# A change to a kernel

A Trainium2 kernel in raw Bass. Each change is traced through the code before it is run; then its result is given, and at the end why.

## The inputs

The reference program's inputs, by name, type and shape:

~~~text
x: float32 [12500, 256]
src: int32 [200000]
dst: int32 [200000]
L0_gnn_W_neigh: float32 [256, 256]
L0_gnn_W_self: float32 [256, 256]
L0_gnn_b_self: float32 [256]
L1_gnn_W0: float32 [256, 256]
L1_gnn_al0: float32 [4, 64]
L1_gnn_ar0: float32 [4, 64]
L1_gnn_b0: float32 [256]
L1_gnn_W1: float32 [256, 256]
L1_gnn_al1: float32 [4, 64]
L1_gnn_ar1: float32 [4, 64]
L1_gnn_b1: float32 [256]
~~~

## The kernel

This version passes the check below. Parts that the changes do not touch are left out, as marked.

~~~python
from contextlib import ExitStack
import concourse.bass as bass
from concourse import mybir
F32 = mybir.dt.float32
I32 = mybir.dt.int32
ACT = mybir.ActivationFunctionType
ALU = mybir.AluOpType
AX = mybir.AxisListType
P = 128
NODES, D, EDGES = 12500, 256, 200000
HEADS, HD = 4, 64
NT = -(-NODES // P)
# ... lines 13 to 26 left out
AW = HEADS * (HD + 1)
ROW = AW + 2 * HEADS
ACC_TILES = NT + 2
GROUP, HALF = 14, 7
NG = NT // GROUP
# ... lines 32 to 38 left out
def gnn_kernel(nc, x, src, dst, w_neigh, w_self, b_self,
               w0, al0, ar0, b0, w1, al1, ar1, b1, out):
    ctx = ExitStack()
    with ctx:
# ... lines 43 to 61 left out
        h0_tab = dram("h0_tab", (NPAD, D))
        z_tab = dram("z_tab", (NPAD, ROW))
        x1_tab = dram("x1_tab", (NPAD, D))
        hin_tab = dram("hin_tab", (NPAD, D))
# ... lines 66 to 71 left out
        acc = sb("acc", [P, ACC_TILES * AW])
# ... lines 73 to 83 left out
        before = sb("before", [P, P])
# ... lines 85 to 91 left out
        wsT = sb("wsT", [P, 2, D])
        wnT = sb("wnT", [P, 2, D])
        wz = [sb(f"wz{i}", [P, 2, D + 2 * HEADS]) for i in range(2)]
        attn = [sb(f"attn{i}", [P, 2, 2 * HEADS]) for i in range(2)]
        bias = [sb(f"bias{i}", [P, D]) for i in range(3)]
        soft = sb("soft", [P, 2 * SLOTS * D + D + 256])
# ... lines 98 to 129 left out
        self_x = soft[:, 0:SLOTS * D].rearrange("p (s d) -> p s d", s=SLOTS)
        self_h = soft[:, SLOTS * D:2 * SLOTS * D].rearrange("p (s d) -> p s d", s=SLOTS)
        self_hT = soft[:, 2 * SLOTS * D:2 * SLOTS * D + D]
        flat = slots[:, :, :, :].rearrange("p a b c -> p (a b c)")
        H = HALF * D
        in_a = flat[:, 0:2 * H].rearrange("p (s t d) -> p s t d", s=2, t=HALF)
        in_b = flat[:, 2 * H:4 * H].rearrange("p (s t d) -> p s t d", s=2, t=HALF)
        z_out = flat[:, 4 * H:4 * H + 2 * HALF * ROW].rearrange("p (s t d) -> p s t d", s=2, t=HALF)
        hot = onehot[:, :, :, :].rearrange("p a b c -> p (a b c)")
        lhs = hot[:, 0:1024].rearrange("p (s c) -> p s c", s=2)
        tmp_a = hot[:, 1024:1536].rearrange("p (s c) -> p s c", s=2)
        tmp_b = hot[:, 1536:2048].rearrange("p (s c) -> p s c", s=2)
        accf = acc[:, :]
        def loop(eng, start, end):
            return nc.Fori(start, end, engines=bass.OrderedEngineSet([eng.engine]), hint_back_edge=True)
        def acc_cols(tile, lo, n):
            return accf[:, bass.ds(tile * AW + lo, n)]
# ... lines 147 to 158 left out
        raw = [in_a[:, i, :, :].rearrange("p t d -> p (t d)")[:, 0:2 * D]
               .rearrange("p (c d) -> p c d", c=2) for i in range(2)]
        wT = in_b[:, 0, :, :].rearrange("p t d -> p (t d)")[:, 0:2 * D].rearrange("p (c d) -> p c d", c=2)
        lane_i = in_b[:, 1, 0, :].bitcast(I32)
        with nc.Block() as block:
# ... lines 164 to 182 left out
            def _(sp):
                n = 0
                for w, to in ((w_self, raw[0]), (w_neigh, raw[1]),
                              (w0, wz[0][:, :, 0:D]), (w1, wz[1][:, :, 0:D])):
                    sp.dma_start(to, w.rearrange("(c p) d -> p c d", p=P)).then_inc(s_wload, 16)
                    n += 16
                for i, b in enumerate((b_self, b0, b1)):
                    sp.dma_start(bias[i][:, :], b.unsqueeze(0).broadcast_to([P, D])).then_inc(s_wload, 16)
                    n += 16
                sp.wait_ge(s_wzero, 2)
                with nc.allow_non_contiguous_dma(reason="columns of the attention vectors, once"):
                    for i, pairs in enumerate(((al0, ar0), (al1, ar1))):
                        for j, a in enumerate(pairs):
                            for h in range(HEADS):
                                lo = (h % 2) * HD
                                c = j * HEADS + h
                                sp.dma_start(attn[i][lo:lo + HD, h // 2, c:c + 1],
# ... lines 200 to 207 left out
        with nc.Block() as block:
            @block.vector
            def _(dve):
                sq = ident[0:ROWS, 0:ROWS]
                nc.vector.tensor_reduce(out=tile_mask[:, :], in_=sq.rearrange("p (h t) -> p t h", h=HEADS),
                                        axis=AX.X, op=ALU.add)
                nc.vector.tensor_reduce(out=head_mask[:, :], in_=sq.rearrange("p (h t) -> p h t", h=HEADS),
                                        axis=AX.X, op=ALU.add)
# ... lines 216 to 219 left out
                for n, (kind, _, to) in enumerate(jobs):
# ... lines 221 to 223 left out
                    view = (to if kind == "T" else wT)[:, :, :]
                    nc.vector.tensor_copy(view.rearrange("p c d -> p (c d)"), ps_x[:, :]).then_inc(s_wc, 1)
                    if kind == "Z":
                        dve.wait_ge(s_wv, to + 1)
                        nc.vector.tensor_copy(wz[to][:, :, D:D + 2 * HEADS],
                                              ps_w[:, 0:16].rearrange("p (c a) -> p c a", c=2)).then_inc(s_mk, 1)
            @block.tensor
            def _(pe):
                for n, (kind, w, to) in enumerate(jobs):
                    if n:
                        pe.wait_ge(s_wc, n)
                    for a in range(2):
                        for b in range(2):
                            last = nc.tensor.transpose(ps_x[:, b * D + a * P:b * D + a * P + P],
                                                       w[:, a, b * P:b * P + P], ident[:, :])
                    last.then_inc(s_wt, 1)
                    if kind == "Z":
                        pe.wait_ge(s_wc, n + 1)
                        if to:
                            pe.wait_ge(s_mk, to)
                        for a in range(2):
                            for b in range(2):
                                last = nc.tensor.matmul(ps_w[:, a * 8:a * 8 + 8], wT[:, b, a * P:a * P + P],
                                                        attn[to][:, b, :], start=(b == 0), stop=(b == 1))
                        last.then_inc(s_wv, 1)
        cols = [0]
        def edge_buf(n, dt=F32):
            v = accf[0:NCH, cols[0]:cols[0] + n]
# ... lines 252 to 272 left out
        zero_view = accf[:, 16384:16384 + EPAD * HEADS // P]
        with nc.Block() as block:
# ... lines 275 to 283 left out
            def _(sp):
                sp.wait_ge(s_pad, 5)
                rows = bass.AP(tensor=dst.tensor, offset=CE - 1, ap=[[CE, whole - 1], [1, CE + 2]])
# ... lines 287 to 293 left out
                with nc.allow_non_contiguous_dma(reason="an edge per quad, once"):
                    sp.dma_start(d_last[0:whole, :], bass.AP(tensor=dst.tensor, offset=QE - 1,
                                                             ap=[[CE, whole], [QE, QUADS]])).then_inc(s_eload, 16)
                    sp.dma_start(d_last[whole:whole + 1, 0:rest // QE],
                                 bass.AP(tensor=dst.tensor, offset=whole * CE + QE - 1,
# ... lines 299 to 302 left out
        with nc.Block() as block:
            @block.vector
            def _(dve):
# ... lines 306 to 318 left out
                V.tensor_scalar(same_f, start_f[:, 0:CE], -1.0, 1.0, ALU.mult, ALU.add)
# ... lines 320 to 330 left out
        with nc.Block() as block:
# ... lines 332 to 364 left out
            def _(dve):
                V = nc.vector
                for j in range(2 * CT):
                    dve.wait_ge(s_eT, j + 1)
                    to, done = ((src_t, s_sT), (negrel, s_dT))[j % 2]
                    V.tensor_copy(to[:, :].rearrange("p (c t) -> p c t", t=CT)[:, :, j // 2],
# ... lines 371 to 380 left out
                V.tensor_scalar(rounds_i[:, :], old[0:1, 0:1], 1.0, None, ALU.add).then_inc(s_sp, 1)
# ... lines 382 to 392 left out
        def half_load(sp, tab, buf, g, half, done, rows_limit):
# ... lines 394 to 399 left out
            else:
                v = tab[bass.ds((g * 2 + half) * HALF * P, HALF * P), :]
                sp.dma_start(buf[:, half, :, :], v.rearrange("(t p) d -> p t d", p=P)).then_inc(done, 16)
        def store_rows(tab, g, half):
            return tab[bass.ds((g * 2 + half) * HALF * P, HALF * P), :].rearrange("(t p) d -> p t d", p=P)
# ... lines 405 to 412 left out
        with nc.Block() as block:
            @block.gpsimd
            def _(pool):
                pool.memset(in_a[:, :, :, :], 0.0).then_inc(s_xz, 1)
                pool.memset(accf, 0.0)
            @block.sync
            def _(sp):
# ... lines 420 to 422 left out
                def store(g, half):
                    sp.wait_ge(s_relu, g * GROUP + half * HALF + HALF)
                    sp.dma_start(store_rows(h0_tab, g, half), in_b[:, half, :, :]).then_inc(s_h0[half], 16)
                load(0, 0)
                load(0, 1)
                with loop(sp, 0, NG - 2) as g:
# ... lines 429 to 440 left out
            def _(dve):
# ... lines 442 to 458 left out
                with loop(dve, 1, NG - 1) as g:
# ... lines 460 to 464 left out
            def _(act):
                def half_relu(g, half, wait_store):
# ... lines 467 to 473 left out
                    for j in range(HALF):
                        nc.scalar.activation(in_b[:, half, j, :], in_a[:, half, j, :], ACT.Relu,
                                             bias=nbias[:, t0 + j:t0 + j + 1],
                                             scale=rstd[:, t0 + j:t0 + j + 1]).then_inc(s_relu, 1)
                for half in range(2):
                    half_relu(0, half, False)
                with loop(act, 1, NG) as g:
# ... lines 481 to 483 left out
        def aggregate(name, table, gat):
            width = ROW if gat else D
            cols_in = AW if gat else D + 1
# ... lines 487 to 507 left out
            with nc.Block() as block:
                @block.vector
                def _(dve):
                    if not gat:
                        nc.vector.memset(slots[:, :, :, D:D + 1], 1.0)
# ... lines 513 to 515 left out
            with nc.Fori(0, rounds) as rnd:
                with nc.Block() as block:
                    @block.sync
                    def _(sp):
                        n0 = sp.snap(rnd * NCH)
                        turn0 = [sp.snap(rnd * u) for u in USES]
                        def self_store(g, k):
                            n = SLOTS * g + k
                            sp.wait_ge(s["self_sum"], n0 + n + 1)
                            sp.dma_start(x1_tab[bass.ds(n * P, P), :], self_x[:, k, :]).then_inc(s["self_stored"][k], 16)
                        def self_load(g, k, peeled, last):
# ... lines 527 to 532 left out
                            else:
                                sp.dma_start(self_x[:, k, :], x[bass.ds(n * P, P), :]).then_inc(s["self_in"][k], 16)
                            sp.dma_start(self_h[:, k, :], h0_tab[bass.ds(n * P, P), :]).then_inc(s["self_in"][k], 16)
                        def load(g, k, peeled, last=False):
# ... lines 537 to 539 left out
                            sp.dma_start(idx[:, k, :], src_t[:, bass.ds(n * CT, CT)]).then_inc(s["idx"][k], 16)
                            if gat:
                                if not peeled:
                                    sp.wait_ge(s["weights"], n0 + n - (SLOTS - 1))
                                sp.dma_start(pen[:, k, :], pen_rows[bass.ds(n, 1), :, :, :]
                                             .rearrange("c h t p -> (c h t) p")).then_inc(s["tables"][k], 16)
                                sp.dma_start(er[:, k, :], er_rows[bass.ds(n, 1), :, :]
                                             .rearrange("c h (t p) -> (c h t) p", p=P)).then_inc(s["tables"][k], 16)
                                sp.dma_start(chain_pen[:, k, :], chain_tab[bass.ds(n, 1), :]
# ... lines 549 to 553 left out
                        with loop(sp, 1, ITER) as g:
# ... lines 555 to 565 left out
                    def _(pool):
                        turn0 = [pool.snap(rnd * u) for u in USES]
                        n0 = pool.snap(rnd * NCH)
                        def gather(g, k, peeled):
# ... lines 570 to 572 left out
                            for q in range(QUADS):
# ... lines 574 to 576 left out
                                for t in range(q * QT, q * QT + QT):
                                    pool.indirect_dma_start(
                                        slots[:, k, t, 0:width], None, table,
                                        bass.IndirectOffsetOnAxis(ap=idx[:, k, t:t + 1], axis=0),
# ... lines 581 to 583 left out
                        with loop(pool, 1, ITER) as g:
# ... lines 585 to 589 left out
                    def _(act):
                        n0 = act.snap(rnd * NCH)
                        def one_hot(g, k, q, free):
# ... lines 593 to 596 left out
                            for t in range(QT):
                                col = n * CT + q * QT + t
                                nc.scalar.activation(onehot[:, b, t, :], lanes[:, :], ACT.Abs,
                                                     bias=negrel[:, bass.ds(col, 1)]).then_inc(s["wz0"], 1)
                            act.wait_ge(s["wz0"], CT * (n0 + n) + q * QT + QT)
                            nc.scalar.activation(onehot[:, b, :, :], onehot[:, b, :, :], ACT.Relu,
                                                 bias=one_c[:, 0:1], scale=-1.0).then_inc(s["onehot"], 1)
                        def weigh(n):
                            act.wait_ge(s["arg"], n + 1)
                            act.wait_ge(s["old_arg"], n + 1)
                            nc.scalar.activation(wrow[:, :], wexp[:, :], ACT.Exp).then_inc(s["weights"], 1)
                        def self_copy(n, first):
# ... lines 609 to 611 left out
                            nc.scalar.activation(self_hT, ps_x[:, 0:D], ACT.Copy).then_inc(s["self_cp"], 1)
# ... lines 613 to 631 left out
                        with loop(act, 1, ITER) as g:
# ... lines 633 to 637 left out
                    def _(pe):
# ... lines 639 to 670 left out
                        def self_products(n, first):
# ... lines 672 to 674 left out
                            for c in range(2):
                                last = T.matmul(ps_w[:, 0:D], self_hT[:, c * P:c * P + P], wsT[:, c, :],
# ... lines 677 to 732 left out
                        with loop(pe, 1, ITER) as g:
# ... lines 734 to 738 left out
                    def _(dve):
# ... lines 740 to 742 left out
                        def add(g, k, q, first):
                            qn = QUADS * (n0 + SLOTS * g + k) + q
                            base = dve.value_load(base_row[0:1, bass.ds(QUADS * (SLOTS * g + k) + q, 1)],
# ... lines 746 to 751 left out
                            to = accf[:, bass.ds(base * AW, 2 * AW)].rearrange("p (w c) -> p w c", w=2)[:, :, 0:cols_in]
                            V.tensor_tensor(to, to, pair[q % 2][:, :, 0:cols_in], ALU.add).then_inc(s["added"], 1)
                        def self_bias(g, k, n):
                            dve.wait_ge(s["self_in"][k], 32 * (turn0[k] + g) + 32)
                            V.tensor_tensor(self_x[:, k, :], self_x[:, k, :], bias[0][:, :],
                                            ALU.add).then_inc(s["self_bias"], 1)
                        def self_sum(k, n):
                            dve.wait_ge(s["self_bias"], n + 1)
                            dve.wait_ge(s["self_mm"], n + 1)
                            V.tensor_tensor(self_x[:, k, :], self_x[:, k, :], ps_w[:, 0:D],
                                            ALU.add).then_inc(s["self_sum"], 1)
                        def scans(k, left, right, out_f, out_b, done_f, done_b):
                            V.tensor_tensor_scan(out_f[:, :], pen[:, k, 0:P], ps_x[0:ROWS, 0:P], left,
                                                 ALU.add, ALU.max).then_inc(s[done_f], 1)
                            V.tensor_tensor_scan(out_b[:, P - 1::-1], pen[:, k, P:0:-1], ps_x[0:ROWS, P - 1::-1], right,
                                                 ALU.add, ALU.max).then_inc(s[done_b], 1)
                        def pack_el(g, k, n):
                            dve.wait_ge(s["rows"][k], 16 * CT * g + 16 * CT)
                            V.tensor_copy(el_cols[:, :].rearrange("p (h t) -> p h t", h=HEADS),
                                          slots[:, k, :, AW:AW + HEADS].rearrange("p t h -> p h t")
# ... lines 772 to 782 left out
                        def carries(k, n, peeled=False):
# ... lines 784 to 787 left out
                            V.tensor_tensor_scan(carry[:, 2 * CT:CT:-1], chain_pen[:, k, 2 * CT - 1:CT - 1:-1],
                                                 ps_c[0:HEADS, 2 * CT - 1:CT - 1:-1], NEG,
                                                 ALU.add, ALU.max).then_inc(s["carry_bwd"], 1)
                            dve.wait_ge(s["carry_old"], n + 1)
                            V.tensor_tensor_scan(carry[:, 1:CT + 1], chain_pen[:, k, 0:CT], ps_c[0:HEADS, 0:CT],
                                                 carry[:, 0:1], ALU.add, ALU.max).then_inc(s["carry_fwd"], 1)
                        def exponents(k, n):
                            dve.wait_ge(s["carry_rows"], n + 1)
                            for side, done in ((0, "in_left"), (1, "in_right")):
                                V.tensor_tensor_reduce(out=scrap[:, side, :], in0=ps_c[0:ROWS, 64 + side * CT:64 + side * CT + CT],
                                                       in1=tile_mask[:, :], scale=1.0, scalar=0.0, op0=ALU.mult,
                                                       op1=ALU.add, accum_out=edge_in[:, side:side + 1]).then_inc(s[done], 1)
                            V.tensor_tensor(logit[:, 0, :], er[:, k, :], ps_x[0:ROWS, 0:P], ALU.add).then_inc(s["e"], 1)
# ... lines 801 to 803 left out
                            V.tensor_tensor(old[:, 0:1], edge_in[:, 0:1], er[:, k, 0:1], ALU.add).then_inc(s["old_e"], 1)
# ... lines 805 to 811 left out
                            V.tensor_tensor(logit[:, 1, :], scan_f[:, :], er[:, k, :], ALU.add).then_inc(s["e_max"], 1)
# ... lines 813 to 821 left out
                        def scale(k, q, n):
                            dve.wait_ge(s["w_cols"], n + 1)
                            v = slots[:, k, q * QT:(q + 1) * QT, 0:AW].rearrange("p t (h d) -> p t h d", h=HEADS)
                            w = ps_w[:, 0:ROWS].rearrange("p (h t) -> p t h", h=HEADS)[:, q * QT:(q + 1) * QT, :]
                            V.tensor_tensor(v, v, w.unsqueeze(3).broadcast_to([P, QT, HEADS, HD + 1]),
# ... lines 827 to 831 left out
                        def rescale_acc(g, k, n, peeled=False):
                            base = dve.value_load(base_row[0:1, bass.ds(QUADS * (SLOTS * g + k), 1)],
                                                  min_val=0, max_val=NT)
                            dve.wait_ge(s["r_cols"], n + 1)
                            V.tensor_scalar(rescale[:, :], ps_d[:, 0:HEADS], 1.0, None, ALU.add).then_inc(s["rescale"], 1)
# ... lines 837 to 839 left out
                            v = accf[:, bass.ds(base * AW, AW)].rearrange("p (h d) -> p h d", h=HEADS)
                            V.tensor_tensor(v, v, rescale[:, :].unsqueeze(2).broadcast_to([P, HEADS, HD + 1]),
                                            ALU.mult).then_inc(s["rescaled"], 1)
                        def chunk(g, k, more=True, first=False):
# ... lines 844 to 848 left out
                            add(g, k, 0, first)
# ... lines 850 to 852 left out
                            add(g, k, 1, first)
# ... lines 854 to 857 left out
                            add(g, k, 2, first)
                            if not gat:
                                self_sum(k, n)
                            if more:
                                scale(k1, 0, n + 1)
                                r_minus_1(n + 1)
                                scale(k1, 1, n + 1)
                            add(g, k, 3, first)
                            if more:
                                scale(k1, 2, n + 1)
                                scale(k1, 3, n + 1)
                                rescale_acc(g1, k1, n + 1)
                        if gat:
# ... lines 871 to 874 left out
                            for q in range(QUADS):
                                scale(0, q, n0)
# ... lines 877 to 880 left out
                        with loop(dve, 1, ITER) as g:
# ... lines 882 to 885 left out
                with nc.Block() as block:
                    @block.vector
                    def _(dve):
# ... lines 889 to 891 left out
                        V.tensor_scalar(lanes[:, :], lanes[:, :], float(WIN), None, ALU.add)
                        V.tensor_copy(row_f, base_row[:, :]).then_inc(b0_, 1)
                        dve.wait_ge(b0_, 3 * rnd + 1)
                        V.tensor_scalar(row_f, row_f, 2.0, float(NT), ALU.add, ALU.min).then_inc(b0_, 1)
# ... lines 896 to 918 left out
        pos_f = tmp_a[:, 0, 0:NT]
        tot_f = tmp_b[:, 0, 0:NT]
        cum_f = tmp_b[:, 1, 0:NT]
        zer_f = tmp_a[:, 1, 0:NT]
        with nc.Block() as block:
            @block.vector
            def _(dve):
# ... lines 926 to 932 left out
                then(V.tensor_copy(deg[:, :], accf.rearrange("p (t c) -> p t c", c=AW)[:, 0:NT, D]))
# ... lines 934 to 937 left out
                then(V.tensor_tensor_scan(cum_f, zer_f, tot_f, 0.0, ALU.add, ALU.add))
                then(V.tensor_tensor(cum_f, cum_f, tot_f, ALU.subtract))
                then(V.tensor_tensor(pos_f, cum_f, ps_x[:, 0:NT], ALU.add))
# ... lines 941 to 958 left out
        with nc.Block() as block:
            @block.sync
            def _(sp):
# ... lines 962 to 971 left out
                with loop(sp, 0, NG - 1) as g:
# ... lines 973 to 980 left out
            def _(dve):
                V = nc.vector
                def mean(g, j, first):
                    if not (first and j < 2):
                        dve.wait_ge(s_tr, g * GROUP + j - 1)
                    V.tensor_scalar(tmp_b[:, j % 2, :], acc_cols(g * GROUP + j, 0, D), deg_inv[:, bass.ds(g * GROUP + j, 1)], None, ALU.mult).then_inc(s_mean, 1)
                def finish(g, j):
# ... lines 988 to 990 left out
                    V.tensor_tensor(v, v, ps_w[:, 0:D] if j % 2 else ps_d[:, 0:D], ALU.add).then_inc(s_x1, 1)
                    dve.wait_ge(s_x1, t + 1)
                    V.bn_stats(stats[:, j, :], v).then_inc(s_st, 1)
                def aggregate_stats(g):
                    dve.wait_ge(s_st, g * GROUP + GROUP)
                    dve.sem_inc(dve_turn, 1)
                    for j in range(GROUP):
                        V.bn_aggr(mvg[:, j, :], stats[:, j, :]).then_inc(s_ag, 1)
                    dve.wait_ge(s_ag, g * GROUP + GROUP)
                    V.tensor_copy(mv[:, bass.ds(g * GROUP, GROUP), :], mvg[:, :, :]).then_inc(s_mv, 1)
                mean(0, 0, True)
                mean(0, 1, True)
                def group(g, first, last=False):
                    for j in range(GROUP):
                        if j == 0 or j == HALF:
                            dve.wait_ge(s_in[j // HALF], 16 * g + 16)
                        if not (last and j >= GROUP - 2):
                            mean(*((g, j + 2) if j + 2 < GROUP else (g + 1, j + 2 - GROUP)), False)
                        finish(g, j)
                    aggregate_stats(g)
                    dve.wait_ge(s_mv, g + 1)
                group(0, True)
                with loop(dve, 1, NG - 1) as g:
                    group(g, False)
                group(NG - 1, False, last=True)
            @block.tensor
            def _(pe):
                T = nc.tensor
                def transposes(g, j, first):
                    t = g * GROUP + j
                    pe.wait_ge(s_mean, t + 1)
                    if not (first and j < 2):
                        pe.wait_ge(s_cp, t - 1)
                    to = pair[j % 2][:, 0, :]
                    for c in range(2):
                        last = T.transpose(to[:, c * P:c * P + P], tmp_b[:, j % 2, c * P:c * P + P], ident[:, :])
                    last.then_inc(s_tr, 1)
                def products(g, j, first):
                    t = g * GROUP + j
                    pe.wait_ge(s_cp, t + 1)
                    if not (first and j < 2):
                        pe.wait_ge(s_x1, t - 1)
                    to = ps_w if j % 2 else ps_d
                    for c in range(2):
                        last = T.matmul(to[:, 0:D], lhs[:, j % 2, c * P:c * P + P], wnT[:, c, :],
                                        start=(c == 0), stop=(c == 1))
                    last.then_inc(s_mm, 1)
                def group(g, first, last=False):
                    for j in range(GROUP):
                        nxt = (g, j + 1) if j + 1 < GROUP else (g + 1, 0)
                        if not (last and j == GROUP - 1):
                            transposes(*nxt, first and j + 1 < GROUP)
                        products(g, j, first)
                transposes(0, 0, True)
                group(0, True)
                with loop(pe, 1, NG - 1) as g:
                    group(g, False)
                group(NG - 1, False, last=True)
            @block.scalar
            def _(act):
                def copies(g, first):
                    for j in range(GROUP):
                        t = g * GROUP + j
                        act.wait_ge(s_tr, t + 1)
                        if not (first and j < 2):
                            act.wait_ge(s_mm, t - 1)
                        nc.scalar.activation(lhs[:, j % 2, 0:D], pair[j % 2][:, 0, 0:D], ACT.Copy).then_inc(s_cp, 1)
                copies(0, True)
                with loop(act, 1, NG) as g:
                    copies(g, False)
        s_sq = sem("s_sq")
        with nc.Block() as block:
            @block.scalar
            def _(act):
                nc.scalar.activation(rstd[:, :], mv[:, :, 1], ACT.Sqrt, bias=eps_c[:, 0:1]).then_inc(s_sq, 1)
            @block.vector
            def _(dve):
                dve.wait_ge(s_sq, 1)
                nc.vector.reciprocal(rstd[:, :], rstd[:, :]).then_inc(s_sq, 1)
                dve.wait_ge(s_sq, 2)
                nc.vector.scalar_tensor_tensor(out=nbias[:, :], in0=mv[:, :, 0], scalar=-1.0, in1=rstd[:, :],
                                               op0=ALU.mult, op1=ALU.mult)
                nc.vector.memset(z_out, 1.0)
# ... lines 1074 to 1080 stand in the diff
            s_hout = [stage_sem(f"node_hout{i}") for i in range(2)]
# ... lines 1082 to 1087 stand in the diff
                return (g, j - 1) if j else (g - 1, GROUP - 1)
            def lhs_copy(eng, g, j, first):
                t = g * GROUP + j
                eng.wait_ge(s["tr"], t + 1)
                if not (first and j < 2):
                    eng.wait_ge(s["mm"], t - 1)
                to, of = lhs[:, j % 2, 0:D], pair[j % 2][:, 0, 0:D]
                (nc.vector.tensor_copy(to, of) if norm else
                 nc.scalar.activation(to, of, ACT.Copy)).then_inc(s["cp"], 1)
            if not norm:
                with nc.Block() as block:
                    @block.vector
                    def _(dve):
                        sums = accf.rearrange("p (t h d) -> p t h d", h=HEADS, d=HD + 1)[:, 0:NT, :, HD]
                        inv = w_inv[:, :].rearrange("p (t h) -> p t h", h=HEADS)
                        nc.vector.tensor_scalar(inv, sums, 1e-30, None, ALU.max).then_inc(s["den"], 1)
                        dve.wait_ge(s["den"], 1)
                        nc.vector.reciprocal(w_inv[:, :], w_inv[:, :])
            with nc.Block() as block:
                @block.sync
                def _(sp):
                    def load(g, half):
                        half_load(sp, x1_tab if norm else hin_tab, in_a, g, half, s_load[half], False)
                    def load_x1(g, half):
                        if final:
                            half_load(sp, x1_tab, in_b, g, half, s_x1l[half], False)
                    def store(g, half, last=False):
# ... lines 1115 to 1122 stand in the diff
                            sp.dma_start(store_rows(hin_tab, g, half), in_b[:, half, :, :]).then_inc(s_hout[half], 16)
                            sp.wait_ge(s["zel"], g * GROUP + half * HALF + HALF)
                            sp.wait_ge(s["z"], g * GROUP + half * HALF + HALF)
                            sp.dma_start(store_rows(z_tab, g, half), z_out[:, half, :, :]).then_inc(s_zout[half], 16)
                        elif not last:
                            sp.dma_start(store_rows(out, g, half), v).then_inc(s_hout[half], 16)
                            load_x1(g + 1, half)
                        elif half == 0:
                            sp.dma_start(store_rows(out, g, half), v).then_inc(s_hout[half], 16)
                        else:
                            full, n = (NT - HALF) * P, (HALF - 1) * P
                            sp.dma_start(out[full:full + n, :].rearrange("(t p) d -> p t d", p=P),
                                         v[:, 0:HALF - 1, :]).then_inc(s_hout[half], 16)
                            sp.dma_start(out[full + n:NODES, :], v[0:LAST_ROWS, HALF - 1, :]).then_inc(s_hout[half], 16)
                    for half in range(2):
                        load(0, half)
                        load_x1(0, half)
                    with loop(sp, 0, NG - 1) as g:
                        for half in range(2):
                            store(g, half)
                    store(NG - 1, 0, last=True)
                    store(NG - 1, 1, last=True)
                    sp.wait_ge(s_hout[0], 16 * NG)
                    sp.wait_ge(s_hout[1], 16 * NG + (16 if final else 0))
                    if not final:
                        sp.wait_ge(s_zout[0], 16 * NG)
                        sp.wait_ge(s_zout[1], 16 * NG)
                @block.scalar
                def _(act):
                    def tile(g, j, first):
                        t = g * GROUP + j
                        if norm:
                            if not first and j % HALF == 0:
                                act.wait_ge(s_hout[j // HALF], 16 * g)
                            if j % HALF == 0:
                                act.wait_ge(s_load[j // HALF], 16 * (g + 1))
# ... lines 1159 to 1167 stand in the diff
                        if not first:
                            act.wait_ge(s_zout[j // HALF], 16 * g)
                        zp = ps_w if j % 2 else ps_d
                        to = z_out[:, j // HALF, j % HALF, 0:AW].rearrange("p (h d) -> p h d", h=HEADS)[:, :, 0:HD]
                        nc.scalar.activation(to, zp[:, 0:D].rearrange("p (h d) -> p h d", h=HEADS),
                                             ACT.Copy).then_inc(s["z"], 1)
                    def group(g, first, last=False, second=False):
                        for j in range(GROUP):
                            if not final:
                                if not norm and not (last and j == GROUP - 1):
                                    lhs_copy(act, *next_tile(g, j), first and j + 1 < GROUP)
                                if not (first and j == 0):
                                    z_copy(*last_tile(g, j), first or (second and j == 0))
                            if not (last and j >= GROUP - ahead):
                                tile(*next_tile(g, j, ahead), first and j + ahead < GROUP)
                    for j in range(ahead):
                        tile(0, j, True)
                    if not norm and not final:
                        lhs_copy(act, 0, 0, True)
                    group(0, True)
                    group(1, False, second=True)
                    with loop(act, 2, NG - 1) as g:
                        group(g, False)
                    group(NG - 1, False, last=True)
                    if not final:
                        z_copy(NG - 1, GROUP - 1, False)
                @block.vector
                def _(dve):
                    V = nc.vector
# ... lines 1197 to 1211 stand in the diff
                        V.tensor_tensor(a, a, in_a[:, j // HALF, j % HALF, :], ALU.add).then_inc(s["res"], 1)
# ... lines 1213 to 1219 stand in the diff
                        dve.wait_ge(s["exp"], t + 1)
# ... lines 1221 to 1229 stand in the diff
                        dve.wait_ge(s["z"], t + 1)
                        if not first:
                            dve.wait_ge(s_zout[j // HALF], 16 * g)
                            if j % HALF == 0:
                                dve.wait_ge(s["scat"][j // HALF], 16 * HALF * g)
                        if j % HALF == 0:
                            V.tensor_copy(pos_stage[:, j:j + HALF],
                                          seg_pos[:, bass.ds(g * GROUP + j, HALF)]).then_inc(s["pos"], 1)
                        zp = ps_w if j % 2 else ps_d
                        V.tensor_copy(z_out[:, j // HALF, j % HALF, AW:ROW], zp[:, D:D + 2 * HEADS]).then_inc(s["zel"], 1)
                        V.tensor_copy(er_stage[:, j, :], zp[:, D + HEADS:D + 2 * HEADS]).then_inc(s["zer"], 1)
                    def group(g, first, last=False, second=False):
                        for j in range(GROUP):
# ... lines 1243 to 1268 stand in the diff
                        group(g, False)
                    group(NG - 1, False, last=True)
                    if not final:
                        tails(NG - 1, GROUP - 1, False)
                def add_bias(pool, g, half):
                    pool.wait_ge(s_load[half], 16 * (g + 1))
                    v = in_a[:, half, :, :]
                    pool.tensor_tensor(v, v, bias[2 if final else layer][:, :].unsqueeze(1)
                                       .broadcast_to([P, HALF, D]), ALU.add).then_inc(s["bias"], 1)
# ... lines 1278 to 1297 stand in the diff
                        T = nc.tensor
                        def transposes(g, j, first):
                            t = g * GROUP + j
                            pe.wait_ge(s["h"], t + 1)
                            if not (first and j < 2):
                                pe.wait_ge(s["cp"], t - 1)
                            for c in range(2):
                                last = T.transpose(pair[j % 2][:, 0, c * P:c * P + P],
                                                   in_b[:, j // HALF, j % HALF, c * P:c * P + P], ident[:, :])
                            last.then_inc(s["tr"], 1)
                        def products(g, j, first):
                            t = g * GROUP + j
                            pe.wait_ge(s["cp"], t + 1)
                            if not (first and j < 2):
                                pe.wait_ge(s["zer"], t - 1)
                            zp = ps_w if j % 2 else ps_d
                            for c in range(2):
                                last = T.matmul(zp[:, 0:D + 2 * HEADS], lhs[:, j % 2, c * P:c * P + P], z_w[:, c, :],
                                                start=(c == 0), stop=(c == 1))
                            last.then_inc(s["mm"], 1)
                        def group(g, first, last=False):
                            for j in range(GROUP):
                                if not (last and j == GROUP - 1):
                                    transposes(*next_tile(g, j), first and j + 1 < GROUP)
                                products(g, j, first)
                        transposes(0, 0, True)
                        group(0, True)
                        with loop(pe, 1, NG - 1) as g:
                            group(g, False)
                        group(NG - 1, False, last=True)
                    @block.gpsimd
                    def _(pool):
                        def scatter(g, half):
                            pool.wait_ge(s["pos"], 2 * g + half + 1)
                            pool.wait_ge(s["zer"], g * GROUP + half * HALF + HALF)
                            pool.sem_inc(pool_turn, 1)
                            for j in range(half * HALF, half * HALF + HALF):
                                pool.indirect_dma_start(
                                    er_start, bass.IndirectOffsetOnAxis(ap=pos_stage[:, j:j + 1], axis=0),
                                    er_stage[:, j, :], None, bounds_check=EPAD - 1,
                                    oob_is_err=False).then_inc(s["scat"][half], 16)
                        if not norm:
                            add_bias(pool, 0, 0)
                            add_bias(pool, 0, 1)
                        with loop(pool, 0, NG - 1) as g:
                            for half in range(2):
                                if not norm:
                                    add_bias(pool, g + 1, half)
                                scatter(g, half)
                        for half in range(2):
                            scatter(NG - 1, half)
                        for half in range(2):
                            pool.wait_ge(s["scat"][half], 16 * HALF * NG)
            clear_stage_sems()
        val = flat[0:NCH, 0:CE * HEADS]
        same = flat[0:NCH, CE * HEADS:CE * HEADS + CE]
        filled = [flat[0:NCH, CE * HEADS + CE:CE * HEADS + 2 * CE], hot[0:NCH, 0:CE]]
        def spread_er(name):
            cut = ACC_TILES // 3 * AW
            s_l = sem(f"{name}_load")
            s_g = sem(f"{name}_first")
            s_f = sem(f"{name}_filled")
            s_o = [sem(f"{name}_out{i}") for i in range(2)]
            with nc.Block() as block:
                @block.sync
                def _(sp):
                    sp.dma_start(val, er_start.rearrange("(c e) h -> c (e h)", e=CE)).then_inc(s_l, 16)
                    sp.dma_start(same, same_tab).then_inc(s_l, 16)
                    for h in range(HEADS):
                        sp.wait_ge(s_f, h + 1)
                        sp.dma_start(er_rows[:, h, :], filled[h % 2]).then_inc(s_o[h % 2], 16)
                    for i in range(2):
                        sp.wait_ge(s_o[i], 16 * HEADS // 2)
                @block.gpsimd
                def _(pool):
                    pool.indirect_dma_start(er_init[:, :], None, z_tab,
                                            bass.IndirectOffsetOnAxis(ap=first_dst[:, 0:1], axis=0)).then_inc(s_g, 16)
                    pool.memset(accf[:, cut:], 0.0)
                @block.vector
                def _(dve):
                    nc.vector.memset(accf[:, 0:cut], 0.0)
                    dve.wait_ge(s_l, 32)
                    dve.wait_ge(s_g, 16)
                    for h in range(HEADS):
                        if h >= 2:
                            dve.wait_ge(s_o[h % 2], 16)
                        nc.vector.tensor_tensor_scan(filled[h % 2], same, val[:, h:CE * HEADS:HEADS],
                                                     er_init[:, AW + HEADS + h:AW + HEADS + h + 1],
                                                     ALU.mult, ALU.add).then_inc(s_f, 1)
        back_count[0] = 2
        node_stage("norm", True, 0, False)
# ... lines 1389 to 1403 left out
def kernel(**inputs):
# ... lines 1405 to 1413 left out
    args.append(nc.dram_tensor("out", (NODES, D), F32, kind="ExternalOutput").ap())
# ... lines 1415 to 1417 left out
~~~

## The check

Each version is built for the chip and then run in the instruction-level simulator with its race detector on. The run must end, and the outputs must be finite and agree with the reference within bounds. A version can fail by a data race, a semaphore race, a deadlock, NaN or inf, wrong values, a read of memory that it has not written, or a refusal by the build. The simulator fills memory that was never written with NaN and refuses most reads of bytes that still belong to an earlier tile. The race detector takes semaphore waits and drains, with what follows from them, as order. Queue order serves between TensorE's matmuls and transposes, except in the row-tile case below; on another engine it does not order a compute instruction's write after an earlier compute instruction's read, whatever the distance. It also counts as data races, when nothing orders them, two engines on one PSUM bank and 32-partition quadrant, reads included; two matmuls from different row tiles of one tiling mode into one bank and quadrant; and two Pool instructions in which different Q7 cores both read or both write the same 16 partitions, the cores being counted from each operand's start partition. A wait on an engine's compute instruction covers its earlier compute instructions. Most reads of SBUF or PSUM bytes last written under another tensor's name are refused, padding included.

## Change 1, to the kernel above

~~~diff
--- before.py
+++ after.py
@@ -1074,7 +1074,7 @@
         def node_stage(name, norm, layer, final):
             s = {n: stage_sem(f"node_{n}") for n in
                  ("h", "tr", "cp", "mm", "z", "zel", "zer", "den", "rec", "div", "res", "bias", "neg", "exp",
-                  "elu", "pos", "with_x1")}
+                  "elu", "pos")}
             s["scat"] = [sem(f"{name}_scat{i}") for i in range(2)]
             s_load = [stage_sem(f"node_load{i}") for i in range(2)]
             s_x1l = [stage_sem(f"node_x1load{i}") for i in range(2)]
@@ -1082,6 +1082,10 @@
             s_zout = [stage_sem(f"node_zout{i}") for i in range(2)]
             z_w = None if final else wz[layer]
             ahead = 3
+            elu_ahead = ahead - 2 if final else ahead - 1
+            depth = HALF if final else 2
+            a_buf = flat[:, 4 * H:5 * H].rearrange("p (s c) -> p s c", s=HALF) if final else tmp_a
+            e_buf = flat[:, 5 * H:6 * H].rearrange("p (s c) -> p s c", s=HALF) if final else tmp_b
             def next_tile(g, j, n=1):
                 return (g, j + n) if j + n < GROUP else (g + 1, j + n - GROUP)
             def last_tile(g, j):
@@ -1115,8 +1119,7 @@
                         if not last:
                             sp.wait_ge(s["h"] if norm else s["res"], g * GROUP + half * HALF + HALF)
                             load(g + 1, half)
-                        sp.wait_ge(s["with_x1"] if final else s["h"],
-                                   2 * g + half + 1 if final else g * GROUP + half * HALF + HALF)
+                        sp.wait_ge(s["h"], g * GROUP + half * HALF + HALF)
                         v = accf[:, bass.ds((g * 2 + half) * HALF * AW, HALF * AW)]
                         v = v.rearrange("p (t c) -> p t c", c=AW)[:, :, 0:D]
                         if not final:
@@ -1159,9 +1162,16 @@
                             nc.scalar.activation(in_b[:, j // HALF, j % HALF, :],
                                                  in_a[:, j // HALF, j % HALF, :], ACT.Relu, bias=nbias[:, bass.ds(t, 1)],
                                                  scale=rstd[:, bass.ds(t, 1)]).then_inc(s["h"], 1)
+                        elif final:
+                            act.wait_ge(s["res"], t + 1)
+                            nc.scalar.activation(e_buf[:, j % depth, :], a_buf[:, j % depth, :], ACT.Relu,
+                                                 scale=-1.0).then_inc(s["neg"], 1)
+                            act.wait_ge(s["neg"], t + 1)
+                            nc.scalar.activation(e_buf[:, j % depth, :], e_buf[:, j % depth, :], ACT.Exp,
+                                                 scale=-1.0).then_inc(s["exp"], 1)
                         else:
                             act.wait_ge(s["neg"], t + 1)
-                            nc.scalar.activation(tmp_b[:, j % 2, :], tmp_b[:, j % 2, :], ACT.Exp).then_inc(s["exp"], 1)
+                            nc.scalar.activation(e_buf[:, j % 2, :], e_buf[:, j % 2, :], ACT.Exp).then_inc(s["exp"], 1)
                     def z_copy(g, j, first):
                         t = g * GROUP + j
                         act.wait_ge(s["mm"], t + 1)
@@ -1197,15 +1207,15 @@
                     def divided(g, j, first):
                         t = g * GROUP + j
                         v = acc_cols(t, 0, AW).rearrange("p (h d) -> p h d", h=HEADS)
-                        if not (first and j < 2):
-                            dve.wait_ge(s["elu"] if final else s["h"], t - 1)
-                        V.tensor_tensor(tmp_a[:, j % 2, :].rearrange("p (h d) -> p h d", h=HEADS), v[:, :, 0:HD],
+                        if not (first and j < depth):
+                            dve.wait_ge(s["elu"] if final else s["h"], t - depth + 1)
+                        V.tensor_tensor(a_buf[:, j % depth, :].rearrange("p (h d) -> p h d", h=HEADS), v[:, :, 0:HD],
                                         w_inv[:, bass.ds(t * HEADS, HEADS)].unsqueeze(2)
                                         .broadcast_to([P, HEADS, HD]),
                                         ALU.mult).then_inc(s["div"], 1)
                     def residual(g, j):
                         t = g * GROUP + j
-                        a = tmp_a[:, j % 2, :]
+                        a = a_buf[:, j % depth, :]
                         if j == 0 or j == HALF:
                             dve.wait_ge(s["bias"], 2 * g + j // HALF + 1)
                         dve.wait_ge(s["div"], t + 1)
@@ -1213,7 +1223,7 @@
                     def negative(g, j):
                         t = g * GROUP + j
                         dve.wait_ge(s["res"], t + 1)
-                        V.tensor_scalar(tmp_b[:, j % 2, :], tmp_a[:, j % 2, :], 0.0, None,
+                        V.tensor_scalar(e_buf[:, j % depth, :], a_buf[:, j % depth, :], 0.0, None,
                                         ALU.min).then_inc(s["neg"], 1)
                     def elu(g, j, first):
                         t = g * GROUP + j
@@ -1221,9 +1231,16 @@
                         if not final and not first and j % HALF == 0:
                             dve.wait_ge(s_hout[j // HALF], 16 * g)
                         to = acc_cols(t, 0, D) if final else in_b[:, j // HALF, j % HALF, :]
-                        V.scalar_tensor_tensor(out=to, in0=tmp_b[:, j % 2, :], scalar=-1.0,
-                                               in1=tmp_a[:, j % 2, :], op0=ALU.add,
+                        V.scalar_tensor_tensor(out=to, in0=e_buf[:, j % depth, :], scalar=-1.0,
+                                               in1=a_buf[:, j % depth, :], op0=ALU.add,
                                                op1=ALU.max).then_inc(s["elu"] if final else s["h"], 1)
+                    def with_x1(g, j):
+                        t = g * GROUP + j
+                        if j % HALF == 0:
+                            dve.wait_ge(s_x1l[j // HALF], 16 * (g + 1))
+                        dve.wait_ge(s["elu"], t + 1)
+                        to = acc_cols(t, 0, D)
+                        V.tensor_tensor(to, to, in_b[:, j // HALF, j % HALF, :], ALU.add).then_inc(s["h"], 1)
                     def tails(g, j, first):
                         t = g * GROUP + j
                         dve.wait_ge(s["mm"], t + 1)
@@ -1243,26 +1260,32 @@
                             if not norm:
                                 if not (last and j >= GROUP - ahead):
                                     divided(*next_tile(g, j, ahead), first and j + ahead < GROUP)
-                                if not (last and j >= GROUP - ahead + 1):
-                                    elu(*next_tile(g, j, ahead - 1), first and j + ahead - 1 < GROUP)
+                                if not (last and j >= GROUP - elu_ahead):
+                                    elu(*next_tile(g, j, elu_ahead), first and j + elu_ahead < GROUP)
                                 if not (last and j >= GROUP - ahead):
                                     residual(*next_tile(g, j, ahead))
+                                if final and not (last and j >= GROUP - elu_ahead):
+                                    with_x1(*next_tile(g, j, elu_ahead))
                             if not final:
                                 if norm and not (last and j == GROUP - 1):
                                     lhs_copy(dve, *next_tile(g, j), first and j + 1 < GROUP)
                                 if not (first and j == 0):
                                     tails(*last_tile(g, j), first or (second and j == 0))
-                            if not norm and not (last and j >= GROUP - ahead):
+                            if not norm and not final and not (last and j >= GROUP - ahead):
                                 negative(*next_tile(g, j, ahead))
                     if norm:
                         lhs_copy(dve, 0, 0, True)
                     else:
                         for j in range(ahead):
                             divided(0, j, True)
-                            if j:
+                            if j and not final:
                                 elu(0, j - 1, True)
                             residual(0, j)
-                            negative(0, j)
+                            if not final:
+                                negative(0, j)
+                        if final:
+                            elu(0, 0, True)
+                            with_x1(0, 0)
                     group(0, True)
                     group(1, False, second=True)
                     with loop(dve, 2, NG - 1) as g:
@@ -1278,20 +1301,9 @@
                 if final:
                     @block.gpsimd
                     def _(pool):
-                        def add_x1(g, half):
-                            pool.wait_ge(s["elu"], g * GROUP + half * HALF + HALF)
-                            pool.wait_ge(s_x1l[half], 16 * (g + 1))
-                            v = accf[:, bass.ds((g * 2 + half) * HALF * AW, HALF * AW)]
-                            v = v.rearrange("p (t c) -> p t c", c=AW)[:, :, 0:D]
-                            pool.tensor_tensor(v, v, in_b[:, half, :, :], ALU.add).then_inc(s["with_x1"], 1)
-                        add_bias(pool, 0, 0)
-                        add_bias(pool, 0, 1)
-                        with loop(pool, 0, NG - 1) as g:
+                        with loop(pool, 0, NG) as g:
                             for half in range(2):
-                                add_bias(pool, g + 1, half)
-                                add_x1(g, half)
-                        add_x1(NG - 1, 0)
-                        add_x1(NG - 1, 1)
+                                add_bias(pool, g, half)
                 if not final:
                     @block.tensor
                     def _(pe):
~~~

### Trace

1. Hunks, in order.
 - The key `"with_x1"` leaves the semaphore dict.
 - `elu_ahead`, `depth`, `a_buf` and `e_buf` are added. In the final stage these are seven-slot views of `flat` at 4H..5H and 5H..6H.
 - The SP store waits on `s["h"]` in every stage.
 - ACT `tile` gains a final branch: Relu, then Exp, on `e_buf`. The other branch is renamed.
 - `divided`, `residual`, `negative` and `elu` use `depth` and the new buffers.
 - DVE gains `with_x1`, which adds `in_b` into `acc` and increments `h`.
 - The DVE group and prologue are reordered.
 - Pool loses `add_x1`; its loop becomes 0..NG of `add_bias`.

2. Non-final stages. With `final` false, `depth` is 2, so `t - depth + 1` is t-1 as before. `elu_ahead` is 2, which was `ahead - 1`; the bound `GROUP - elu_ahead` is 12, which was `GROUP - ahead + 1`. `a_buf`/`e_buf` are `tmp_a`/`tmp_b`. In the prologue, `if j and not final` and `if not final: negative` keep the old calls. These stages are unchanged.

3. Space and overlap. H = 7*256 = 1792, so `a_buf` is columns 7168..8960 and `e_buf` is 8960..10752. `z_out` already spans 7168 to 7168 + 2*7*268 = 10920, so both views lie inside an existing range of `flat`. `in_a` ends at 3584 and `in_b` at 7168, so they are disjoint. Could `w_inv`, whose declaration is left out, lie there? The non-final attention stage uses `w_inv` through `divided` while `z_out` is being filled, so the passing code needs the two disjoint, and the new views are a subset of `z_out`. The `z_out` ones are lost, but the final stage has `z_copy` and `tails` only under `if not final`. The underlying name stays `slots`.

4. First writers. `divided` writes all 256 columns of an `a_buf` slot; the ACT Relu writes all of an `e_buf` slot before Exp reads it. Earlier stores of `z_out` end with `sp.wait_ge(s_zout[...], 16 * NG)`, and later users of `slots` sit in earlier Blocks. The DMA loads into `in_a` at the start of this stage rest on the same Block boundary. No NaN read arises.

5. One tile, t, on the final path.
 - `divided(t)` increments `div`; `residual(t)` waits `s["div"], t + 1` and increments `res`.
 - ACT waits `s["res"], t + 1`, runs Relu with scale -1 and increments `neg`; it waits `s["neg"], t + 1`, runs Exp in place and increments `exp`.
 - DVE `elu(t)` waits `s["exp"], t + 1`, reads both slots, writes `acc_cols(t, 0, D)` and increments `elu`.
 - `with_x1(t)` waits `s["elu"], t + 1`, adds, and increments `h`.
 
 Every same-engine read after write has a wait, which the Trainium skill's VectorE page demands, since its DRAIN is not a visibility fence. For `elu(t)` overwriting the `acc` columns read by `divided(t)`, the chain div, res, neg, exp orders it.

6. Arithmetic. Relu(-a) = -min(a,0); Exp with scale -1 gives exp(min(a,0)); `elu` forms max(exp(min(a,0)) - 1, a). For a = 2 that is max(0, 2) = 2; for a = -1 it is max(-0.632, -1) = -0.632. Adding x1 follows, as Pool did. Values agree. The operands are fp32 SBUF with all 128 partitions from partition 0, and the activation scale is an immediate, so they are legal for ACT and DVE.

7. Slot reuse. Slots follow j % 7, and 14 is a multiple of 7, so the slot is t % 7. Tile 7 in group 0: `first and j < depth` is false, so it waits `elu` at 7-6 = 1, meaning `elu(0)` is finished. Tile 14, called at j=11 of group 0 with first false, waits 8, so `elu(7)` is finished. Tile 97 waits 91, so `elu(90)`. Is the ACT write to `e_buf` ordered after `elu(t-7)` has read it? ACT waits `res` t+1; `residual(t)` waits `div` t+1; `divided(t)` waited for `elu(t-7)`. The path is complete. ACT's read of the `a_buf` slot precedes `exp`, which precedes that `elu`. Both buffers close.

8. DVE order and progress. The prologue runs divided and residual for 0, 1, 2, then `elu(0)` and `with_x1(0)`. Iteration 0 runs divided(3), elu(1), residual(3), with_x1(1). ACT's prologue serves tiles 0..2 and then t+3. `elu(t+1)` needs ACT tile t+1, whose residual was issued two iterations earlier. `divided(t+3)` needs elu count t-3, and elus through t are already issued. In the last group, elu and with_x1 stop at j=12, on tile 97; divided and residual stop at j=10, also tile 97. ACT stops at j=10. Each tile is done once, 98 in all.

9. `in_a` handshakes. Pool trip g waits `s_load[half], 16 * (g + 1)`, and NG=7 trips match loads 0..6 (two before the loop, then `load(g + 1, half)` for g=0..5). Could residual(14), at j=11 of group 0, stall? It needs bias count 3, hence load(1,0), issued by SP after `res` 7, already met. residual(21), at j=4 of group 1, needs load(1,1), which follows SP's `h` 7 (with_x1(6), j=5 of group 0) and `res` 14. Both come earlier on DVE. The reload of `in_a` follows `res`, which follows the bias wait, so Pool's write and DVE's reads are ordered.

10. `in_b` handshakes. with_x1(14), at j=13 of group 0, waits `s_x1l[0]` at 32; load_x1(1,0) is issued after `h` 7, reached at j=5. with_x1(21), at j=6 of group 1, needs load_x1(1,1), issued after `h` 14, reached at j=12 of group 0. Can a wait on `s_x1l[half]` be met by a later load's partial increments? Load g+1 is issued only after `h` covers the half, and the wait for g stands before that half's first add. At most one load per semaphore is in flight, so no mixing occurs. The same wait orders the overwrite of `in_b` after its reads.

11. Stores. SP waits `s["h"], g * GROUP + half * HALF + HALF`, and `h` comes only from DVE's `with_x1` in the final stage, so a count of 7 means tiles 0..6 are complete. The DMA reads seven tiles that DVE no longer touches; with_x1(7) works on other columns. The last half stores rows through `LAST_ROWS` after `h` 98, and the final `s_hout` waits are unchanged.

12. Removed pieces. All uses of `with_x1` as a semaphore are gone: SP's wait, Pool's increment and the key. `neg` is incremented in the final stage by ACT alone, since `negative` is guarded by `not final`. The body of `clear_stage_sems` is left out; `h` and `neg` are `stage_sem` names that earlier stages already cycle through it. Removing Pool's `add_x1` also removes its `elu` and `s_x1l` waits, both now on DVE. Pool's remaining instructions work on the 128 partitions of separate halves, and a half returns only after its `s_load` wait.

13. Weighing. No step leaves an unordered pair, a cyclic wait or a changed value. The riskiest access is ACT's Relu write into an `e_buf` slot that DVE's `elu(t-7)` read; `dve.wait_ge(s["elu"] if final else s["h"], t - depth + 1)` closes it through `div` and `res`. The `in_b` reload is closed by SP's `h` wait. The forecast is that the version passes, with residual doubt only about left-out lines.

Verdict before the run: it passes the check (chance of passing: 90 in 100).

### Result

The version passed the check.

## Why change 1 passed

A near version deadlocked:

~~~text
DeadlockException: Deadlock detected!
simulate(): machine quiescent with 38 timeline(s) still parked — deadlock:
  core 0 I-10438: parked on SemWait { wait: SyncWait { sync_type: semaphore, id: 181, ant_name: Some("node_neg"), wait_mode: sem_ge_imm, wait_value: Some(3), wait_reg: None }, receive_overhead_ns: 8 }
  core 0 I-10939: parked on SemWait { wait: SyncWait { sync_type: semaphore, id: 169, ant_name: Some("node_h"), wait_mode: sem_ge_imm, wait_value: Some(1), wait_reg: None }, receive_overhead_ns: 7 }
[cut]
~~~

From that version to this one:

~~~diff
--- before.py
+++ after.py
@@ -1279,11 +1279,12 @@
                         for j in range(ahead):
                             divided(0, j, True)
+                            if j and not final:
+                                elu(0, j - 1, True)
                             residual(0, j)
                             if not final:
                                 negative(0, j)
-                        for j in range(elu_ahead):
-                            elu(0, j, True)
-                            if final:
-                                with_x1(0, j)
+                        if final:
+                            elu(0, 0, True)
+                            with_x1(0, 0)
                     group(0, True)
                     group(1, False, second=True)
~~~

The easiest place to break was the vector engine's prologue in the stage that is neither `norm` nor `final`. There `depth` is 2, so `divided(0, 2, True)` fails `first and j < depth` and waits `s["h"]` for 2 - 2 + 1 = 1. Only `elu(0, 0, True)` on the same engine supplies that count, so it must be issued earlier. The line `if j and not final:` with `elu(0, j - 1, True)` does this: `elu` of tile 0 is issued at j = 1, before `divided` at j = 2.

The near version issued all three `divided`/`residual`/`negative` trips first and ran `elu` in a later loop. The wait stood ahead of the instruction that would satisfy it. Its message fits: I-10939 waits `node_h` for 1, and I-10438 waits `node_neg` for 3, which is tile 2's `negative`, behind the stuck `divided`. I-10939 is likely that `divided`, though the tensor engine's `transposes` of tile 0 waits for the same value, and the list is cut.

In the final stage `depth` is 7, so the `divided` of the three prologue tiles never waits for a slot, and `elu(0, 0, True)` with `with_x1(0, 0)` may follow the loop. The rule comes from the code: an in-order engine cannot wait for its own later instruction.

The trace in hindsight. The forecast was right. Step 2 decided it for the fragile stage: it keeps the old prologue calls with `depth` 2, yet it did not run `divided(0, 2, True)` against its `h` wait of 1. Step 8 ran the prologue only for the final stage, and step 13 named an `e_buf` reuse as riskiest, not this order.

Recounted: 98 tiles, waits of 1, 8 and 91 for tiles 7, 14 and 97, and the `z_out` end at 10920.

Steps 3 and 12 touch left-out lines: the place of `w_inv` is inferred, and the body of `clear_stage_sems` is not printed. The pass settles both for the simulator's check; a chip run is not run.

To carry over. When a change reorders a pipeline's prologue or makes buffer depth depend on the stage, run the prologue once per stage value and check that each slot-reuse wait whose release comes from the waiting engine itself has its releasing instruction issued earlier on that same engine.
